# A change to a kernel

A Trainium2 kernel in raw Bass. Each change is traced through the code before it is run; then its result is given, and at the end why.

## The reference

~~~python
import numpy as np
import jax
import jax.numpy as jnp
def _softmax(x, axis=-1):
    return jax.nn.softmax(x, axis=axis)
def _gelu(x):
    return jax.nn.gelu(x, approximate=True)
def _silu(x):
    return jax.nn.silu(x)
def _sigmoid(x):
    return jax.nn.sigmoid(x)
def _layernorm(x, axis=-1, eps=1e-05):
    m = jnp.mean(x, axis=axis, keepdims=True)
    v = jnp.var(x, axis=axis, keepdims=True)
    return (x - m) / jnp.sqrt(v + eps)
def _scatter_add(tgt, idx, src, axis=0):
    return tgt.at[idx].add(src)
def _segment_sum(src, seg, n):
    return jax.ops.segment_sum(src, seg, n)
kernel_name = 'mk_gnn_resnorm_d1_gnn_r8_366a8a'
def setup_inputs(seed: int=0):
    np.random.seed(seed)
    _w = jnp.asarray
    def _rec_inputs():
        import jax
        import jax.numpy as jnp
        _gk = jax.random.key(seed)
        x = -0.0003713 + 1 * jax.random.normal(jax.random.fold_in(_gk, 1), (6250, 256), jnp.float32)
        src = jax.random.randint(jax.random.fold_in(_gk, 2), (200000,), 0, 6250, jnp.int32)
        dst = jnp.minimum((6250 * jax.random.uniform(jax.random.fold_in(_gk, 3), (200000,)) ** 2.0).astype(jnp.int32), 49999)
        _o = jnp.argsort(dst, stable=True)
        src = src[_o]
        dst = dst[_o]
        edge_attr_16 = -0.000153872 + 1.00011 * jax.random.normal(jax.random.fold_in(_gk, 11), (200000, 16), jnp.float32)
        edge_attr_4 = 0.0007022 + 0.999661 * jax.random.normal(jax.random.fold_in(_gk, 12), (200000, 4), jnp.float32)
        return (x, src, dst, edge_attr_16, edge_attr_4)
    x, src, dst, edge_attr_16, edge_attr_4 = _rec_inputs()
    def _L0_gnn_setup():
        import jax, jax.numpy as jnp
        import numpy as np
        N, E, C, R, HID = (6250, 62500, 64, 16, 64)
        key = jax.random.key(seed)
        ks = jax.random.split(key, 24)
        g = lambda k, shape, s=1.0: jax.random.normal(k, shape, dtype=jnp.float32) * s
        cs = C ** (-0.5)
        inp = {'h': g(ks[0], (N, 4 * C)), 'edge_index': jax.random.randint(ks[1], (2, E), 0, N), 'edge_sh': g(ks[2], (E, 4)), 'edge_rbf': g(ks[3], (E, R)), 'W_up0': g(ks[4], (C, C), cs), 'W_up1': g(ks[5], (C, C), cs), 'M1': g(ks[6], (R, HID), R ** (-0.5)), 'M2': g(ks[7], (HID, HID), HID ** (-0.5)), 'M3': g(ks[8], (HID, HID), HID ** (-0.5)), 'M4': g(ks[9], (HID, 4 * C), HID ** (-0.5)), 'W_lin0': g(ks[10], (C, C), cs), 'W_lin1': g(ks[11], (C, C), cs), 'Wsc0': g(ks[12], (C, C), cs), 'Wsc1': g(ks[13], (C, C), cs), 'Wc0': g(ks[14], (C, 5)), 'Wc1': g(ks[15], (C, 4)), 'WB0': g(ks[16], (C, C), cs), 'WB1': g(ks[17], (C, C), cs), 'gamma0': jnp.ones((C,), jnp.float32), 'beta0': jnp.zeros((C,), jnp.float32), 'gamma1': jnp.ones((C,), jnp.float32)}
        return inp
    _L0_gnn_all = _L0_gnn_setup()
    _L0_gnn_in = {k: v for k, v in _L0_gnn_all.items() if k in ('W_up0', 'W_up1', 'M1', 'M2', 'M3', 'M4', 'W_lin0', 'W_lin1', 'Wsc0', 'Wsc1', 'Wc0', 'Wc1', 'WB0', 'WB1', 'gamma0', 'beta0', 'gamma1')}
    del _L0_gnn_all
    return {'x': x, 'src': src, 'dst': dst, 'edge_attr_16': edge_attr_16, 'edge_attr_4': edge_attr_4, 'L0_gnn_W_up0': _L0_gnn_in['W_up0'], 'L0_gnn_W_up1': _L0_gnn_in['W_up1'], 'L0_gnn_M1': _L0_gnn_in['M1'], 'L0_gnn_M2': _L0_gnn_in['M2'], 'L0_gnn_M3': _L0_gnn_in['M3'], 'L0_gnn_M4': _L0_gnn_in['M4'], 'L0_gnn_W_lin0': _L0_gnn_in['W_lin0'], 'L0_gnn_W_lin1': _L0_gnn_in['W_lin1'], 'L0_gnn_Wsc0': _L0_gnn_in['Wsc0'], 'L0_gnn_Wsc1': _L0_gnn_in['Wsc1'], 'L0_gnn_Wc0': _L0_gnn_in['Wc0'], 'L0_gnn_Wc1': _L0_gnn_in['Wc1'], 'L0_gnn_WB0': _L0_gnn_in['WB0'], 'L0_gnn_WB1': _L0_gnn_in['WB1'], 'L0_gnn_gamma0': _L0_gnn_in['gamma0'], 'L0_gnn_beta0': _L0_gnn_in['beta0'], 'L0_gnn_gamma1': _L0_gnn_in['gamma1']}
def reference(x, src, dst, edge_attr_16, edge_attr_4, L0_gnn_W_up0, L0_gnn_W_up1, L0_gnn_M1, L0_gnn_M2, L0_gnn_M3, L0_gnn_M4, L0_gnn_W_lin0, L0_gnn_W_lin1, L0_gnn_Wsc0, L0_gnn_Wsc1, L0_gnn_Wc0, L0_gnn_Wc1, L0_gnn_WB0, L0_gnn_WB1, L0_gnn_gamma0, L0_gnn_beta0, L0_gnn_gamma1):
    import jax
    import jax.numpy as jnp
    def _L0_gnn_ref(h, edge_index, edge_sh, edge_rbf, W_up0, W_up1, M1, M2, M3, M4, W_lin0, W_lin1, Wsc0, Wsc1, Wc0, Wc1, WB0, WB1, gamma0, beta0, gamma1):
        import jax, jax.numpy as jnp
        import numpy as np
        N, E, C, R, HID = (6250, 62500, 64, 16, 64)
        n = h.shape[0]
        h0 = h[:, :C]
        h1 = h[:, C:].reshape(n, C, 3)
        up0 = h0 @ W_up0
        up1 = jnp.einsum('ncx,cd->ndx', h1, W_up1)
        r = jax.nn.silu(edge_rbf @ M1)
        r = jax.nn.silu(r @ M2)
        r = jax.nn.silu(r @ M3)
        tpw = (r @ M4).reshape(-1, 4, C)
        snd, rcv = (edge_index[0], edge_index[1])
        x0 = up0[snd]
        x1 = up1[snd]
        sh0 = edge_sh[:, 0]
        sh1 = edge_sh[:, 1:]
        inv3 = 1.0 / jnp.sqrt(jnp.float32(3.0))
        m0e = tpw[:, 0] * x0 * sh0[:, None] + tpw[:, 3] * jnp.einsum('ecx,ex->ec', x1, sh1) * inv3
        m1e = tpw[:, 1][:, :, None] * x0[:, :, None] * sh1[:, None, :] + tpw[:, 2][:, :, None] * x1 * sh0[:, None, None]
        msg0 = jax.ops.segment_sum(m0e, rcv, num_segments=n)
        msg1 = jax.ops.segment_sum(m1e, rcv, num_segments=n)
        A0 = msg0 @ W_lin0
        A1 = jnp.einsum('ncx,cd->ndx', msg1, W_lin1)
        sc0 = h0 @ Wsc0
        sc1 = jnp.einsum('ncx,cd->ndx', h1, Wsc1)
        vv = jnp.sum(A1 * A1, -1)
        B0 = Wc0[:, 0] * A0 + Wc0[:, 1] * A0 * A0 + Wc0[:, 2] * vv + Wc0[:, 3] * A0 ** 3 + Wc0[:, 4] * A0 * vv
        B1 = (Wc1[:, 0] + Wc1[:, 1] * A0 + Wc1[:, 2] * A0 * A0 + Wc1[:, 3] * vv)[..., None] * A1
        o0 = B0 @ WB0 + sc0
        o1 = jnp.einsum('ncx,cd->ndx', B1, WB1) + sc1
        eps = jnp.float32(1e-05)
        mu = jnp.mean(o0, 0)
        xc = o0 - mu
        var = jnp.mean(xc * xc, 0)
        n0 = xc * jax.lax.rsqrt(var + eps) * gamma0 + beta0
        nrm1 = jnp.mean(jnp.sum(o1 * o1, -1) / 3.0, 0)
        n1 = o1 * (jax.lax.rsqrt(nrm1 + eps) * gamma1)[None, :, None]
        return jnp.concatenate([n0, n1.reshape(n, 3 * C)], -1)
    edge_index = jnp.stack([src, dst])
    x = _layernorm(x + _L0_gnn_ref(x, edge_index, edge_attr_4, edge_attr_16, L0_gnn_W_up0, L0_gnn_W_up1, L0_gnn_M1, L0_gnn_M2, L0_gnn_M3, L0_gnn_M4, L0_gnn_W_lin0, L0_gnn_W_lin1, L0_gnn_Wsc0, L0_gnn_Wsc1, L0_gnn_Wc0, L0_gnn_Wc1, L0_gnn_WB0, L0_gnn_WB1, L0_gnn_gamma0, L0_gnn_beta0, L0_gnn_gamma1), axis=-1)
    return x
_drawn_inputs = setup_inputs
def setup_inputs(seed=0):
    import zlib
    import numpy as np
    out = dict(_drawn_inputs(seed))
    spreads = {'L0_gnn_gamma0': (1.0, 0.2), 'L0_gnn_beta0': (0.0, 0.1), 'L0_gnn_gamma1': (1.0, 0.2)}
    factors = {'L0_gnn_Wsc0': 8.0, 'L0_gnn_Wsc1': 8.0}
    for name, (base, spread) in spreads.items():
        noise = np.random.default_rng([zlib.crc32(name.encode()), seed]).standard_normal(out[name].shape)
        drawn = base * np.exp(spread * noise) if base else spread * noise
        out[name] = jnp.asarray(drawn.astype(out[name].dtype))
    for name, factor in factors.items():
        out[name] = (out[name] * factor).astype(out[name].dtype)
    return out
~~~

## The kernel

This version passes the check below. Parts that the changes do not touch are left out, as marked.

~~~python
from contextlib import ExitStack
import concourse.bass as bass
from concourse import mybir
from concourse.alu_op_type import AluOpType as ALU
ACT = mybir.ActivationFunctionType
AX = mybir.AxisListType
F32 = mybir.dt.float32
I32 = mybir.dt.int32
BF16 = mybir.dt.bfloat16
P = 128
C = 64
J = 4
F = J * C
TG = 8
GE = TG * P
SLOTS = 4
BANKS = 4
STRIP = P // BANKS
NEAR = 24
REACH = 88
# ... lines 21 to 27 stand in the diff
class Shapes:
    def __init__(self, nodes, edges):
        self.nodes = nodes
        self.edges = edges
        self.tiles = -(-(nodes + REACH) // (2 * P))
        self.half = self.tiles * P
# ... lines 34 to 37 left out
        self.full_tiles = -(-edges // P)
        self.dump = self.rows
# ... lines 40 to 46 stand in the diff
def strip_of(bank):
    return STRIP * (first_tile(bank) // 2)
# ... lines 49 to 60 left out
def at_least(engine, semaphore, value):
    if isinstance(value, int) and value <= 0:
        return
    engine.wait_ge(semaphore, value)
def clear(engine, passed):
    engine.sem_inc(passed, 1)
# ... lines 67 to 81 stand in the diff
    looped(1, first, False)
    unrolled(first)
    looped(first + 1, final, True)
# ... lines 85 to 91 stand in the diff
    with engine.Fori(2, groups // SLOTS - 1) as i:
        for u in range(SLOTS):
# ... lines 94 to 96 left out
def in_pairs(engine, step, count, begin=0):
    last = count // 2 - 2
# ... lines 99 to 106 left out
def slot_of(i, u, ahead=0):
    return i + (u + ahead) // SLOTS, (u + ahead) % SLOTS
def build(nc, x_cm, edges_in, hand_in, dst_pt, dst_rows, first_dst, rbf_in, w_up_dram, table_dram, out, sz):
    G = sz.groups
    with ExitStack() as top:
        def sem(name):
            return top.enter_context(nc.semaphore(name))
        def keep(name, shape, dt=F32):
            return top.enter_context(nc.sbuf_tensor(name, shape, dt))
        up_dram = nc.dram_tensor("up_rows", (sz.rows, F), F32, kind="Internal").ap()
# ... lines 117 to 123 stand in the diff
        parts = {}
        for name, width in WEIGHT_PARTS:
            parts[name] = table[:, at:at + width]
            at += width
        w_m4 = parts["w_m4"]
        eps_col = keep("eps_col", [P, 1])
        lane_row = keep("lane_row", [P, P])
        lane_col = keep("lane_col", [P, 1])
        rel = keep("rel", [P, sz.edge_tiles], BF16)
        strip_at = keep("strip_at", [P, G])
        base_i = keep("base_i", [P, G], I32)
        misfit = keep("misfit", [1, 1], I32)
        edges = [keep(f"edges{s}", [P, 5 * TG]) for s in range(SLOTS)]
        idx = [edges[s][:, 0:TG].bitcast(I32) for s in range(SLOTS)]
        sh = [edges[s][:, TG:5 * TG].rearrange("p (t k) -> p t k", t=TG) for s in range(SLOTS)]
        rbf_slots = keep("rbf", [P, 4 * P])
        rbf = [rbf_slots[32 * s:32 * (s + 1), :] for s in range(SLOTS)]
        loaded = [sem(f"loaded{s}") for s in range(SLOTS)]
        table_in = sem("table_in")
        def load_edges(sp, g, u):
            sp.dma_start(edges[u][:, :], edges_in[bass.ds(g * P, P), :]).then_inc(loaded[u], 16)
            sp.dma_start(rbf[u], rbf_in[bass.ds(g * 32, 32), :]).then_inc(loaded[u], 16)
        with ExitStack() as ctx:
            def sb(name, shape, dt=F32):
                return ctx.enter_context(nc.sbuf_tensor(name, shape, dt))
            CH = 2
            chunks = [range(t, min(t + CH, sz.tiles)) for t in range(0, sz.tiles, CH)]
# ... lines 151 to 164 left out
            up_ps = [[ctx.enter_context(nc.psum_tensor(f"up_ps{s}_{q}", [P, J, 2, C], F32))
# ... lines 166 to 169 left out
            x_in = [sem(f"p1_x_in{k}") for k in range(len(chunks))]
# ... lines 171 to 177 left out
            block = ctx.enter_context(nc.Block())
            @block.sync
# ... lines 180 to 187 stand in the diff
                sp.dma_start(first_i[:, :, :].rearrange("p j g -> p (j g)"),
                             first_dst.to_broadcast([P, BANKS * G])).then_inc(dst_in, 16)
                sp.dma_start(table[:, :], table_dram).then_inc(table_in, 16)
                for k in range(2, len(chunks)):
# ... lines 192 to 194 left out
                for s in range(2):
                    sp.wait_ge(up_out[s], 16 * ((len(chunks) + 1 - s) // 2))
            @block.gpsimd
            def _(pool):
                nc.gpsimd.memset(identity[:, :], 0.0).then_inc(patterns, 1)
                nc.gpsimd.iota(lane_row_i[:, :], [[1, P]], base=0, channel_multiplier=0).then_inc(patterns, 1)
                nc.gpsimd.iota(lane_col_i[:, :], [[0, 1]], base=0, channel_multiplier=1).then_inc(patterns, 1)
                pool.wait_ge(patterns, 3)
                nc.gpsimd.affine_select(out=identity[:, :], in_=identity[:, :], compare_op=ALU.not_equal,
                                        fill=1.0, base=0, pattern=[[-1, P]],
                                        channel_multiplier=1).then_inc(patterns, 1)
                nc.gpsimd.memset(sums[:, :, :], 0.0).then_inc(patterns, 1)
                pool.wait_ge(patterns, 5)
            @block.scalar
            def _(act):
                def project(k):
                    s = k % 2
                    at_least(act, up_out[s], 16 * (k // 2))
                    for q, t in enumerate(chunks[k]):
                        act.wait_ge(up_done, t + 1)
                        nc.scalar.activation(up_sb[s][:, q, :, :, :].rearrange("p h j c -> p j h c"),
                                             up_ps[s][q][:, :, :, :], ACT.Copy).then_inc(copied, 1)
                    act.wait_ge(copied, chunks[k].stop)
                    act.dma_start(
                        up_dram[2 * P * chunks[k].start:2 * P * chunks[k].stop, :].rearrange("(q p) f -> p q f", p=P),
                        up_sb[s][:, 0:len(chunks[k]), :, :, :].rearrange("p q h j c -> p (q h) (j c)"),
                    ).then_inc(up_out[s], 16)
                for k in range(len(chunks)):
                    project(k)
            @block.vector
            def _(dve):
# ... lines 226 to 230 left out
                for h in range(2):
                    cols = slice(h * C, (h + 1) * C)
# ... lines 233 to 291 left out
            def _(pe):
                pe.wait_ge(w_up_in, 16)
                def project(k):
                    s = k % 2
                    pe.wait_ge(x_in[k], 16)
                    if k >= 2:
# ... lines 298 to 304 stand in the diff
                    project(k)
                pe.wait_ge(far_made, 1)
                nc.tensor.matmul(count_ps[:, :], ones[:, :], far[:, 0:1], start=True, stop=True).then_inc(counted, 1)
# ... lines 308 to 318 stand in the diff
    G = sz.groups
    def full(g):
        return min(TG, max(0, sz.full_tiles - g * TG)) if isinstance(g, int) else TG
    def tiles_of(g, b):
        return min(2, max(0, full(g) - first_tile(b)))
    w_m1, w_m2, w_m3, w_m4 = parts["w_m1"], parts["w_m2"], parts["w_m3"], parts["w_m4"]
    with ExitStack() as ctx:
        def sb(name, shape, dt=F32):
            return ctx.enter_context(nc.sbuf_tensor("near_" + name, shape, dt))
        def ps(name, shape):
            return ctx.enter_context(nc.psum_tensor("near_" + name, shape, F32))
        def sem(name):
            return ctx.enter_context(nc.semaphore("near_" + name))
# ... lines 332 to 339 left out
        shift = [sb(f"shift{s}", [P, REACH]) for s in range(2)]
# ... lines 341 to 352 left out
        gathered = [sem(f"gathered{s}") for s in range(SLOTS)]
# ... lines 354 to 361 left out
            sem(f"{name}_cleared") for name in ("gathers", "loads", "fetches"))
        hand_idx_in, by_hand = sem("hand_idx_in"), [sem(f"by_hand{s}") for s in range(2)]
# ... lines 364 to 370 stand in the diff
                g = SLOTS * i + u
                if not (isinstance(g, int) and g < SLOTS):
                    at_least(sp, prod_done, BANKS * (g - SLOTS + 1))
                    clear(sp, loads_cleared)
                    load_edges(sp, g, u)
# ... lines 376 to 385 stand in the diff
                    clear(sp, fetches_cleared)
                begin, end = bundle(q)
                _loads, rows = nc.values_load_multi_w_load_instructions(
                    hand_idx[0:1, begin:end], engines=(mybir.EngineType.SP,), min_val=0, max_val=sz.rows - 1,
                    skip_runtime_bounds_check_because="sources are rows of x, as for the gathers")
                for p, row in zip(range(begin, end), rows):
                    sp.dma_start(X[SLOTS - 1][p:p + 1, TG, :],
                                 up_dram[bass.ds(row, 1), :]).then_inc(by_hand[q % 2], 16)
            with path.fast(sp):
                run_steps(sp, step, sz, 0)
                sp.wait_ge(added, G)
        @block.gpsimd
        def _(pool):
            def step(i, u, k, m, r):
                g = SLOTS * i + u
                pool.wait_ge(loaded[u], 16 * n_in * (i + 1))
                at_least(pool, prod_done, BANKS * (g - SLOTS + 1))
                clear(pool, gathers_cleared)
                for t in range(full(g) - in_hand(u, m, r)):
                    pool.indirect_dma_start(
                        out=X[u][:, t, :], out_offset=None, in_=up_dram[:, :],
                        in_offset=bass.IndirectOffsetOnAxis(ap=idx[u][:, t:t + 1], axis=0),
                    ).then_inc(gathered[u], 16)
            with path.fast(pool):
                run_steps(pool, step, sz, 0)
        @block.tensor
        def _(pe):
# ... lines 413 to 469 left out
            def step(i, u, k, m, r):
# ... lines 471 to 473 left out
                ahead = not (static and g + 1 >= G)
                here = not (static and g >= G)
# ... lines 476 to 509 left out
        def _(act):
# ... lines 511 to 521 left out
            def step(i, u, k, m, r):
                g = SLOTS * i + u
                static = isinstance(g, int)
                ni, nu = slot_of(i, u, 1)
                if not (static and g + 1 >= G):
                    silu(0, ni, nu)
                    silu(1, ni, nu)
                    silu(2, ni, nu)
                if not (static and not 1 <= g <= G):
                    copy_strips(g - 1, (u - 1) % 2)
                if k is not None and u == 0:
                    node.take(act, k, 0, tile_ps, k)
                if k is not None and u == SLOTS - 1:
                    node.give(act, k, 0, tile_ps)
# ... lines 536 to 545 left out
        def _(dve):
            def make_hot(g, i, u):
# ... lines 548 to 554 left out
                nc.vector.tensor_tensor(hot[u % 2][:, :, :, :],
                                        marks.unsqueeze(2).to_broadcast([P, TG, 4, NEAR]),
                                        sh[u][:, :, :].unsqueeze(3).to_broadcast([P, TG, 4, NEAR]),
                                        ALU.mult).then_inc(hot_done, 1)
            def make_shift(g, u):
                at_least(dve, shifted, g - 1)
                nc.vector.tensor_tensor(shift[u % 2][:, :], lanes,
                                        strip_at[:, bass.ds(g, 1)].to_broadcast([P, REACH]),
                                        ALU.is_equal).then_inc(shift_done, 1)
            def products(g, i, u, m, r, b):
                n = tiles_of(g, b)
                if n == 0:
# ... lines 567 to 574 stand in the diff
                    for s in range(2):
                        dve.wait_ge(by_hand[s], 16 * hand_rows[s] * (m + 1))
                dve.wait_ge(mm4, BANKS * g + b + 1)
                nc.vector.tensor_tensor(prod[u % 2][:, t, 0::7, :], tpw_ps[b][:, 0:n, 0::3, :],
                                        X[u][:, from_t, 0:C].unsqueeze(2).to_broadcast([P, n, 2, C]), ALU.mult)
# ... lines 580 to 585 left out
            def add_nodes(g):
                first = dve.value_load(base_i[0:1, bass.ds(g, 1)], min_val=0, max_val=sz.rows - REACH)
                here = sums[:, :, bass.ds(first, REACH)]
# ... lines 589 to 591 left out
            def step(i, u, k, m, r):
                g = SLOTS * i + u
                static = isinstance(g, int)
                here = not (static and g >= G)
# ... lines 596 to 622 left out
def edges_any(nc, block, path, sz, up_dram, sums_dram, dst_pt, dst_rows, load_edges, idx, sh, rbf, loaded, parts,
              lane_col, base_i, sums):
    G = sz.groups
# ... lines 626 to 629 left out
    with ExitStack() as ctx:
        def sb(name, shape, dt=F32):
            return ctx.enter_context(nc.sbuf_tensor("any_" + name, shape, dt))
        def ps(name, shape):
            return ctx.enter_context(nc.psum_tensor("any_" + name, shape, F32))
        def sem(name):
            return ctx.enter_context(nc.semaphore("any_" + name))
# ... lines 637 to 643 left out
        scaled = [sb(f"scaled{s}", [P, TG, 2, C]) for s in range(2)]
# ... lines 645 to 652 left out
        before = sb("before", [P, TG, P], BF16)
# ... lines 654 to 668 left out
        gathered = [sem(f"gathered{s}") for s in range(SLOTS)]
# ... lines 670 to 688 left out
        def _(sp):
            def step(i, u):
                g = SLOTS * i + u
                at_least(sp, msg_done, g - SLOTS + 1)
                if not (isinstance(g, int) and g < SLOTS):
                    load_edges(sp, g, u)
                at_least(sp, rank_step, 4 * (g - 2) + 1)
                sp.dma_start(drow_i[:, u % 2, :],
                             dst_rows[bass.ds(g, 1), :].to_broadcast([P, GE])).then_inc(drow_in[u % 2], 16)
            with path.general(sp):
                sp.dma_start(dst_i, dst_pt).then_inc(dst_in, 16)
                sp.wait_ge(zeros_made, 1)
                per = sz.sum_rows // P
                sp.dma_start(sums_dram.rearrange("(p r) f -> p r f", p=P),
                             zeros[:, :].unsqueeze(1).to_broadcast([P, per, F])).then_inc(zeroed, 16)
# ... lines 704 to 711 stand in the diff
                if not (static and g >= G):
                    pool.wait_ge(loaded[u], 16 * n_in * (i + 1))
                    at_least(pool, msg_done, g - SLOTS + 1)
                    clear(pool, gathers_cleared)
                    for t in range(TG):
# ... lines 717 to 719 left out
                        ).then_inc(gathered[u], 16)
# ... lines 721 to 744 left out
        def _(pe):
# ... lines 746 to 774 left out
            def step(i, u):
# ... lines 776 to 778 left out
                ahead = not (static and g + 1 >= G)
                here = not (static and g >= G)
# ... lines 781 to 800 left out
        def _(act):
            def silu(layer, i, u):
# ... lines 803 to 805 left out
                bank = hid_ps[(u + layer % 2) % 2]
# ... lines 807 to 839 left out
            def step(i, u):
# ... lines 841 to 843 left out
                ahead = not (static and g + 1 >= G)
                here = not (static and g >= G)
# ... lines 846 to 881 left out
        def _(dve):
            def make_hot(g, i, u):
                dve.wait_ge(drow_in[u % 2], 16 * (2 * i + u // 2 + 1))
                at_least(dve, summed, TG * (g - 1))
                here = rel[:, bass.ds(g * TG, TG)].unsqueeze(2).to_broadcast([P, TG, P])
# ... lines 887 to 928 left out
            def step(i, u):
# ... lines 930 to 933 left out
                ahead = not (static and g + 1 >= G)
# ... lines 935 to 965 left out
            with path.general(dve):
                nc.vector.memset(zeros[:, :], 0.0).then_inc(zeros_made, 1)
                dve.wait_ge(dst_in, 16)
                nc.vector.tensor_tensor(rel[:, :].rearrange("p (g t) -> p g t", t=TG),
                                        dst_i.rearrange("p (g t) -> p g t", t=TG),
                                        base_i[:, :].unsqueeze(2).to_broadcast([P, G, TG]),
                                        ALU.subtract).then_inc(rel_done, 1)
                nc.vector.tensor_copy(base_f[:, :], base_i[:, :]).then_inc(rel_done, 1)
                dve.wait_ge(rel_done, 2)
                dve.wait_ge(lower_made, 2)
# ... lines 976 to 981 stand in the diff
        def sem(name):
            return ctx.enter_context(nc.semaphore("collect_" + name))
        def ps(name, shape):
            return ctx.enter_context(nc.psum_tensor("collect_" + name, shape, F32))
        rows = [ctx.enter_context(nc.sbuf_tensor(f"collect_rows{s}", [P, F], F32)) for s in range(2)]
# ... lines 987 to 992 left out
        def _(sp):
            def load(i, s):
                n = 2 * i + s
                at_least(sp, turned, n - 1)
                sp.dma_start(rows[s][:, :], sums_dram[bass.ds(n * P, P), :]).then_inc(rows_in[s], 16)
            with path.general(sp):
                in_pairs(sp, load, tiles)
                sp.wait_ge(node.o_squared, sz.tiles)
        @block.tensor
        def _(pe):
            def turn(i, s):
                n = 2 * i + s
                pe.wait_ge(rows_in[s], 16 * (i + 1))
                at_least(pe, kept, n - 1)
                for b in range(2):
                    done = nc.tensor.transpose(turn_ps[s][:, b, :], rows[s][:, b * P:(b + 1) * P], identity[:, :])
                done.then_inc(turned, 1)
            with path.general(pe):
                in_pairs(pe, turn, tiles)
                pe.wait_ge(kept, tiles)
                for k in range(sz.tiles):
                    at_least(pe, node.o_squared, k)
                    node.linear(pe, k, 0, tile_ps)
                    node.back(pe, k, 0, tile_ps)
        @block.scalar
        def _(act):
            def keep(i, s):
                n = 2 * i + s
                act.wait_ge(turned, n + 1)
                nc.scalar.activation(sums[:, :, bass.ds(n * P, P)], turn_ps[s][:, :, :], ACT.Copy).then_inc(kept, 1)
            with path.general(act):
                in_pairs(act, keep, tiles)
                for k in range(sz.tiles):
                    node.take(act, k, 0, tile_ps, k)
                    node.give(act, k, 0, tile_ps)
        @block.vector
        def _(dve):
            with path.general(dve):
                for k in range(sz.tiles):
                    for part in range(9):
                        node.contract(dve, k, 0, acc[:, :], part)
                for k in range(sz.tiles):
                    node.add_up(dve, k)
class NodeWork:
    def __init__(self, nc, ctx, sz, x, sums, parts):
        def sb(name, shape):
            return ctx.enter_context(nc.sbuf_tensor("node_" + name, shape, F32))
        def sem(name):
            return ctx.enter_context(nc.semaphore("node_" + name))
        self.nc, self.sums = nc, sums
        self.x = x
        self.w_lin = parts["w_lin"].rearrange("p (v c) -> p v c", v=3)
        self.w_self, self.w_back = (parts[name].rearrange("p (v c) -> p v c", v=2) for name in ("w_self", "w_back"))
# ... lines 1046 to 1073 left out
    def contract(self, dve, k, s, acc, part):
        nc, step = self.nc, self.poly_step
# ... lines 1076 to 1103 left out
        if part == 6:
            dve.wait_ge(step, 7 * k + 6)
            nc.vector.scalar_tensor_tensor(out=acc, in0=vv, scalar=self.poly0[:, 4:5], in1=acc, op0=ALU.mult,
                                           op1=ALU.add).then_inc(step, 1)
        if part == 7:
            dve.wait_ge(step, 7 * k + 7)
            nc.vector.scalar_tensor_tensor(out=acc, in0=acc, scalar=self.poly0[:, 0:1], in1=a0, op0=ALU.add,
                                           op1=ALU.mult).then_inc(self.acc_done, 1)
        if part == 8:
            dve.wait_ge(self.acc_done, k + 1)
# ... lines 1114 to 1124 stand in the diff
        nc = self.nc
        act.wait_ge(self.o_done, k + 1)
        nc.scalar.activation(self.outputs(k), bank[:, :, :].rearrange("p (b e) n -> p b (e n)", b=2),
                             ACT.Copy).then_inc(self.o_out, 1)
        nc.scalar.activation(self.a_sq[s][:, :, :], bank[:, 1:4, :], ACT.Square,
                             accum_out=self.o1_squares[:, bass.ds(k, 1)]).then_inc(self.o_squared, 1)
    def add_up(self, dve, k):
        dve.wait_ge(self.o_out, k + 1)
        self.nc.vector.tensor_reduce(self.o0_sums[:, bass.ds(k, 1)], self.sums[:, 0, bass.ds(k * (2 * P), P)], AX.X,
                                     ALU.add).then_inc(self.o_summed, 1)
def finish(nc, block, sz, x, sums, out, identity, fold_halves, parts, eps_col, node):
    Q = 2
    batches = [range(t, min(t + Q, sz.tiles)) for t in range(0, sz.tiles, Q)]
# ... lines 1138 to 1140 left out
    with ExitStack() as ctx:
        def sb(name, shape, dt=F32):
            return ctx.enter_context(nc.sbuf_tensor("fin_" + name, shape, dt))
        def ps(name, shape):
            return ctx.enter_context(nc.psum_tensor("fin_" + name, shape, F32))
        def sem(name):
            return ctx.enter_context(nc.semaphore("fin_" + name))
# ... lines 1148 to 1151 left out
        mean = sb("mean", [P, 2])
        power = sb("power", [P, 2])
# ... lines 1154 to 1160 stand in the diff
        rs = [sb(f"rs{s}", [P, Q, 2]) for s in range(2)]
        nb = [sb(f"nb{s}", [P, Q, 2]) for s in range(2)]
        y = [sb(f"y{s}", [P, Q, 2, F]) for s in range(2)]
        z_ps = [[ps(f"z_ps{s}_{q}", [P, J, P]) for q in range(Q)] for s in range(2)]
# ... lines 1165 to 1167 left out
        gain_step = sem("gain_step")
        z_done, z_turned = sem("z_done"), sem("z_turned")
        bn_step, mv_done, sd_done = sem("bn_step"), sem("mv_done"), sem("sd_done")
# ... lines 1171 to 1181 stand in the diff
                s = m % 2
                sp.wait_ge(y_done, tiles.stop)
                sp.dma_start(out[2 * P * tiles.start:2 * P * tiles.stop, :].rearrange("(a p) f -> p a f", p=P),
                             y[s][:, 0:len(tiles), :, :].rearrange("p q h f -> p (q h) f")).then_inc(y_out[s], 16)
            for s in range(2):
                sp.wait_ge(y_out[s], 16 * ((len(batches) + 1 - s) // 2))
        @block.tensor
        def _(pe):
# ... lines 1190 to 1194 left out
            pe.wait_ge(mean_done, 1)
            nc.tensor.matmul(stat_ps[:, 1:4], fold_halves[:, :], total[:, 1:4], start=True,
# ... lines 1197 to 1207 stand in the diff
        def _(act):
            nc.scalar.activation(unused[:, :], eps_col[:, 0:1], ACT.Sqrt)
            act.wait_ge(mean_done, 1)
            nc.scalar.activation(squares[:, 0:whole * P].rearrange("p (t n) -> p t n", n=P), o[:, 0, 0:whole, 0, :],
                                 ACT.Square, bias=mean[:, 1:2], accum_out=total[:, 1:2]).then_inc(squares_done, 1)
# ... lines 1213 to 1221 left out
            nc.scalar.activation(root[:, :], power[:, :], ACT.Sqrt, bias=eps_col[:, 0:1]).then_inc(root_done, 1)
            for m, tiles in enumerate(batches):
                s, used = m % 2, len(tiles)
                act.wait_ge(mv_done, 2 * tiles.stop)
                nc.scalar.activation(sd[s][:, 0:used, :], mv[s][:, 0:used, :, 1], ACT.Sqrt,
                                     bias=eps_col[:, 0:1]).then_inc(sd_done, 1)
                act.wait_ge(nb_done, m + 1)
# ... lines 1229 to 1238 stand in the diff
            dve.wait_ge(node.o_summed, sz.tiles)
            dve.wait_ge(node.o_squared, sz.tiles)
            nc.vector.tensor_reduce(total[:, 0:1], node.o0_sums[:, :], AX.X, ALU.add).then_inc(total0, 1)
            nc.vector.tensor_reduce(total[:, 3:4], node.o1_squares[:, :], AX.X, ALU.add)
# ... lines 1243 to 1245 left out
            nc.vector.tensor_scalar(mean[:, 1:2], stat_ps[:, 0:1], -1.0 / nodes, None, ALU.mult).then_inc(mean_done, 1)
# ... lines 1247 to 1250 left out
            nc.vector.tensor_scalar(power[:, 0:1], power[:, 0:1], 1.0 / nodes, None, ALU.mult).then_inc(power_done, 1)
            dve.wait_ge(root_done, 1)
            nc.vector.reciprocal(gain[:, 0:2], root[:, :]).then_inc(gain_step, 1)
            dve.wait_ge(gain_step, 1)
            nc.vector.tensor_tensor(gain[:, 2:3], gain[:, 0:1], affine[:, 0:1], ALU.mult)
            nc.vector.tensor_tensor(gain[:, 3:4], gain[:, 1:2], affine[:, 2:3], ALU.mult).then_inc(gain_step, 1)
            dve.wait_ge(gain_step, 2)
            nc.vector.tensor_tensor(shift[:, 0:1], mean[:, 1:2], gain[:, 2:3], ALU.mult).then_inc(gain_step, 1)
# ... lines 1259 to 1283 stand in the diff
                for q, t in enumerate(tiles):
                    dve.wait_ge(z_turned, t + 1)
                    for h in range(2):
                        nc.vector.bn_stats(bn[s][:, q, h, :],
                                           z_ps[s][q][:, :, h * C:(h + 1) * C]).then_inc(bn_step, 1)
# ... lines 1289 to 1293 left out
            def scales(m):
                tiles, s = batches[m], m % 2
                used = len(tiles)
                dve.wait_ge(sd_done, m + 1)
                at_least(dve, y_done, tiles.start - Q)
                nc.vector.reciprocal(rs[s][:, 0:used, :], sd[s][:, 0:used, :]).then_inc(rs_done, 1)
                dve.wait_ge(rs_done, m + 1)
# ... lines 1301 to 1316 stand in the diff
        both = np.zeros((2 * m.shape[0], 2 * m.shape[1]), m.dtype)
        both[:m.shape[0], :m.shape[1]] = m
# ... lines 1319 to 1329 left out
    parts = {
        "w_lin": w_lin, "w_self": scalar_vector("Wsc"), "w_back": scalar_vector("WB"),
        "w_m1": np.tile(two_blocks(w["M1"]), (SLOTS, 1)),
        "w_m2": two_blocks(w["M2"]), "w_m3": two_blocks(w["M3"]), "w_m4": two_blocks(m4),
        "poly0": np.tile(w["Wc0"], (2, 1)), "poly1": np.tile(w["Wc1"], (2, 1)), "affine": np.tile(affine, (2, 1)),
    }
    return scalar_vector("W_up"), np.concatenate([parts[name] for name, _width in WEIGHT_PARTS], axis=1)
def kernel(x, src, dst, edge_attr_16, edge_attr_4, **layer):
# ... lines 1338 to 1340 left out
    x, src, dst, rbf, sh = (np.asarray(v) for v in (x, src, dst, edge_attr_16, edge_attr_4))
    sz = Shapes(x.shape[0], src.shape[0])
# ... lines 1343 to 1349 stand in the diff
    rbf_p = np.pad(rbf, ((0, more), (0, 0))).reshape(sz.groups, 2, 4 * P, 16)
    arrays = {
        "x_cm": x_cm,
# ... lines 1353 to 1359 stand in the diff
        "rbf_in": rbf_p.transpose(0, 1, 3, 2).reshape(sz.groups * 32, 4 * P),
    }
    arrays["w_up"], arrays["table"] = lay_out_weights(
        {name.removeprefix("L0_gnn_"): np.asarray(v) for name, v in layer.items()})
# ... lines 1364 to 1366 left out
           for name, a in arrays.items()}
    out = nc.dram_tensor("out_dram", (sz.rows, F), F32, kind="ExternalOutput").ap()
# ... lines 1369 to 1372 stand in the diff
~~~

## The check

Each version is built for the chip and then run in the instruction-level simulator with its race detector on. The run must end, and the outputs must be finite and agree with the reference within bounds. A version can fail by a data race, a semaphore race, a deadlock, NaN or inf, wrong values, a read of memory that it has not written, or a refusal by the build. The simulator fills memory that was never written with NaN and refuses most reads of bytes that still belong to an earlier tile.

## Change 1, to the kernel above

~~~diff
--- before.py
+++ after.py
@@ -21,7 +21,8 @@
 OWN_DOTS = 2
 EPS = 1e-5
 LATE = 2
-BUNDLES = 7
+TURN = 3
+BUNDLES = SLOTS * TURN - 2
 WEIGHT_PARTS = (("w_lin", 9 * C), ("w_self", 2 * P), ("w_back", 2 * P), ("w_m1", P), ("w_m2", P), ("w_m3", P),
                 ("w_m4", 2 * F), ("poly0", 5), ("poly1", 4), ("affine", 3))
 WEIGHT_COLUMNS = sum(width for _name, width in WEIGHT_PARTS)
@@ -40,7 +41,7 @@
         self.sum_rows = self.rows + P
         self.rounds = self.groups // SLOTS
         self.early = self.tiles - LATE
-        self.hand_tiles = self.rounds // 2
+        self.hand_tiles = self.rounds // TURN
         self.node_from = self.rounds - self.early
 def first_tile(bank):
     return 4 * (bank % 2) + 2 * (bank // 2)
@@ -67,15 +68,15 @@
 def bundle(q):
     return q * P // BUNDLES, (q + 1) * P // BUNDLES
 def run_steps(engine, step, sz, extra):
-    first, final = sz.node_from // 2, (sz.rounds - 1) // 2
+    first, final = sz.node_from // TURN, (sz.rounds - 1) // TURN
     def unrolled(m):
-        for i in range(2 * m, min(2 * m + 2, sz.rounds)):
+        for i in range(TURN * m, min(TURN * m + TURN, sz.rounds)):
             for u in range(SLOTS):
-                step(i, u, i - sz.node_from if i >= sz.node_from else None, m, i % 2)
+                step(i, u, i - sz.node_from if i >= sz.node_from else None, m, i % TURN)
     def looped(begin, end, nodes):
         with engine.Fori(begin, end) as m:
-            for r in range(2):
-                i = 2 * m + r
+            for r in range(TURN):
+                i = TURN * m + r
                 for u in range(SLOTS):
                     step(i, u, i - sz.node_from if nodes else None, m, r)
     unrolled(0)
@@ -85,7 +86,7 @@
     unrolled(final)
     for g in range(sz.groups, sz.groups + extra):
         i = g // SLOTS
-        step(i, g % SLOTS, None, i // 2, i % 2)
+        step(i, g % SLOTS, None, i // TURN, i % TURN)
 def run_groups(engine, step, groups, extra):
     for g in range(2 * SLOTS):
         step(g // SLOTS, g % SLOTS)
@@ -117,7 +118,7 @@
         sums_dram = nc.dram_tensor("message_sums", (sz.sum_rows, F), F32, kind="Internal").ap()
         identity = keep("identity", [P, P])
         fold_halves = keep("fold_halves", [P, P])
-        x = keep("x", [P, J, sz.half])
+        x = keep("x", [P, sz.tiles, J, P])
         sums = keep("sums", [P, 2, sz.rows])
         table = keep("table", [P, WEIGHT_COLUMNS])
         at = 0
@@ -180,8 +181,9 @@
             def _(sp):
                 sp.dma_start(w_up[:, :, :].rearrange("p v c -> p (v c)"), w_up_dram).then_inc(w_up_in, 16)
                 def load(k):
-                    at = slice(chunks[k].start * P, chunks[k].stop * P)
-                    sp.dma_start(x[:, :, at], x_cm[:, :, at]).then_inc(x_in[k], 16)
+                    at = slice(chunks[k].start, chunks[k].stop)
+                    sp.dma_start(x[:, at, :, :].rearrange("p t j n -> p (t j n)"),
+                                 x_cm[:, at.start * F * 2:at.stop * F * 2]).then_inc(x_in[k], 16)
                 load(0)
                 load(1)
                 sp.dma_start(dst_i[:, :], dst_pt).then_inc(dst_in, 16)
@@ -298,7 +300,7 @@
                         pe.wait_ge(copied, chunks[k - 2].stop)
                     for q, t in enumerate(chunks[k]):
                         for j in range(J):
-                            last = nc.tensor.matmul(up_ps[s][q][:, j, :, :], x[:, j, t * P:(t + 1) * P],
+                            last = nc.tensor.matmul(up_ps[s][q][:, j, :, :], x[:, t, j, :],
                                                     w_up[:, min(j, 1), :], start=True, stop=True)
                         last.then_inc(up_done, 1)
                 for k in range(len(chunks)):
@@ -308,11 +310,12 @@
         with nc.Block() as block:
             path = Path(misfit)
             node = NodeWork(nc, top, sz, x, sums, parts)
+            any_pool = edges_any(nc, block, path, sz, up_dram, sums_dram, dst_pt, dst_rows, load_edges, idx, sh, rbf,
+                                 loaded, parts, lane_col, base_i, sums)
+            collect(nc, block, path, sz, sums_dram, identity, sums, node)
             edges_near(nc, block, path, sz, up_dram, hand_in, load_edges, idx, sh, rbf, loaded, parts, lane_row, rel, strip_at,
                        base_i, sums, node)
-            edges_any(nc, block, path, sz, up_dram, sums_dram, dst_pt, dst_rows, load_edges, idx, sh, rbf, loaded,
-                      parts, lane_col, base_i, sums)
-            collect(nc, block, path, sz, sums_dram, identity, sums, node)
+            block.gpsimd(any_pool)
             finish(nc, block, sz, x, sums, out, identity, fold_halves, parts, eps_col, node)
 def edges_near(nc, block, path, sz, up_dram, hand_in, load_edges, idx, sh, rbf, loaded, parts, lane_row, rel, strip_at, base_i,
                sums, node):
@@ -364,7 +367,7 @@
         n_in = 2
         hand_rows = [sum(bundle(q)[1] - bundle(q)[0] for q in range(s, BUNDLES, 2)) for s in range(2)]
         def in_hand(u, m, r):
-            return r == 1 and u == SLOTS - 1 and not (isinstance(m, int) and m >= sz.hand_tiles)
+            return r == TURN - 1 and u == SLOTS - 1 and not (isinstance(m, int) and m >= sz.hand_tiles)
         @block.sync
         def _(sp):
             def step(i, u, k, m, r):
@@ -376,10 +379,10 @@
                 phase = SLOTS * r + u
                 if phase == 2 and not (isinstance(m, int) and m >= sz.hand_tiles):
                     sp.dma_start(hand_idx[:, :], hand_in[bass.ds(m, 1), :]).then_inc(hand_idx_in, 16)
-                if phase >= 3 and not (isinstance(m, int) and m >= sz.hand_tiles):
-                    fetch_rows(m, phase - 3)
-                if phase < 2 and not (isinstance(m, int) and m < 1):
-                    fetch_rows(m - 1, phase + 5)
+                if phase >= SLOTS - 1 and not (isinstance(m, int) and m >= sz.hand_tiles):
+                    fetch_rows(m, phase - SLOTS + 1)
+                if phase == 0 and not (isinstance(m, int) and m < 1):
+                    fetch_rows(m - 1, BUNDLES - 1)
             def fetch_rows(n, q):
                 if q == 0:
                     sp.wait_ge(hand_idx_in, 16 * (n + 1))
@@ -567,8 +570,8 @@
                     return
                 t = from_t = slice(first_tile(b), first_tile(b) + n)
                 if b == 0:
-                    pair = 2 * TG - 1 if u == SLOTS - 1 else 2 * TG
-                    dve.wait_ge(gathered[u], 16 * (pair * m + TG * r + full(g) - in_hand(u, m, r)))
+                    turn = TG * TURN - (u == SLOTS - 1)
+                    dve.wait_ge(gathered[u], 16 * (turn * m + TG * r + full(g) - in_hand(u, m, r)))
                     at_least(dve, summed, g - 1)
                 if b == BANKS - 1 and in_hand(u, m, r):
                     from_t = slice(TG - 2, TG + 1, 2)
@@ -704,8 +707,7 @@
                 sp.wait_ge(rel_done, 1)
                 run_groups(sp, step, G, 0)
                 sp.wait_ge(scattered, 16 * G * TG)
-        @block.gpsimd
-        def _(pool):
+        def pool_body(pool):
             def step(i, u):
                 g = SLOTS * i + u
                 static = isinstance(g, int)
@@ -976,6 +978,7 @@
                 sum_first(0, 0)
                 sum_last(0, 0)
                 run_groups(dve, step, G, 0)
+        return pool_body
 def collect(nc, block, path, sz, sums_dram, identity, sums, node):
     tiles = sz.rows // P
     with ExitStack() as ctx:
@@ -1114,11 +1117,11 @@
             nc.vector.scalar_tensor_tensor(out=self.b[s][:, 0, :], in0=vv, scalar=self.poly0[:, 2:3], in1=acc,
                                            op0=ALU.mult, op1=ALU.add).then_inc(self.b_done, 1)
     def back(self, pe, k, s, bank):
-        nc, here, b = self.nc, self.x[:, :, bass.ds(k * P, P)], self.b[s]
+        nc, here, b = self.nc, self.x[:, bass.ds(k, 1), :, :], self.b[s]
         pe.wait_ge(self.b_done, 2 * k + 2)
-        nc.tensor.matmul(bank[:, 0, :], self.w_self[:, 0, :], here[:, 0, :], start=True, stop=False)
+        nc.tensor.matmul(bank[:, 0, :], self.w_self[:, 0, :], here[:, 0, 0, :], start=True, stop=False)
         nc.tensor.matmul(bank[:, 0, :], self.w_back[:, 0, :], b[:, 0, :], start=False, stop=True)
-        nc.tensor.matmul(bank[:, 1:4, :], self.w_self[:, 1, :], here[:, 1:4, :], start=True, stop=False)
+        nc.tensor.matmul(bank[:, 1:4, :], self.w_self[:, 1, :], here[:, 0, 1:4, :], start=True, stop=False)
         nc.tensor.matmul(bank[:, 1:4, :], self.w_back[:, 1, :], b[:, 1:4, :], start=False,
                          stop=True).then_inc(self.o_done, 1)
     def give(self, act, k, s, bank):
@@ -1154,7 +1157,7 @@
         root = sb("root", [P, 2])
         gain = sb("gain", [P, 4])
         shift = sb("shift", [P, 2])
-        z = [sb(f"z{s}", [P, J, Q * P]) for s in range(2)]
+        z = [sb(f"z{s}", [P, Q, J, P]) for s in range(2)]
         bn = [sb(f"bn{s}", [P, Q, 2, 6]) for s in range(2)]
         mv = [sb(f"mv{s}", [P, Q, 2, 2]) for s in range(2)]
         sd = [sb(f"sd{s}", [P, Q, 2]) for s in range(2)]
@@ -1171,11 +1174,8 @@
         rs_done, nb_done = sem("rs_done"), sem("nb_done")
         moments_cleared = sem("moments_cleared")
         y_done = sem("y_done")
+        scaled, scalars_done = sem("scaled"), sem("scalars_done")
         y_out = [sem(f"y_out{s}") for s in range(2)]
-        def features(row, bank, h):
-            cols = slice(h * C, (h + 1) * C)
-            return ((row[:, 0:C], bank[:, 0, cols]),
-                    (row[:, C:F].rearrange("p (c k) -> p k c", k=3), bank[:, 1:4, cols]))
         @block.sync
         def _(sp):
             for m, tiles in enumerate(batches):
@@ -1197,11 +1197,12 @@
                              stop=True).then_inc(folded, 1)
             for m, tiles in enumerate(batches):
                 s = m % 2
-                pe.wait_ge(z_done, 2 * (m + 1) + tiles.stop)
+                pe.wait_ge(scalars_done, m + 1)
+                pe.wait_ge(z_done, 2 * (m + 1))
                 for q, t in enumerate(tiles):
                     at_least(pe, y_done, t - 2 * Q + 1)
                     for j in range(J):
-                        last = nc.tensor.transpose(z_ps[s][q][:, j, :], z[s][:, j, q * P:(q + 1) * P],
+                        last = nc.tensor.transpose(z_ps[s][q][:, j, :], z[s][:, q, j, :],
                                                    identity[:, :])
                     last.then_inc(z_turned, 1)
         @block.scalar
@@ -1229,10 +1230,21 @@
                 at_least(act, y_out[s], 16 * (m // 2))
                 for q in range(used):
                     for h in range(2):
-                        for to, frm in features(y[s][:, q, h, :], z_ps[s][q], h):
-                            last = nc.scalar.activation(to, frm, ACT.Identity, bias=nb[s][:, q, h:h + 1],
-                                                        scale=rs[s][:, q, h:h + 1])
+                        last = nc.scalar.activation(y[s][:, q, h, :].rearrange("p (j c) -> p j c", j=J),
+                                                    z_ps[s][q][:, :, h * C:(h + 1) * C], ACT.Identity,
+                                                    bias=nb[s][:, q, h:h + 1], scale=rs[s][:, q, h:h + 1])
                     last.then_inc(y_done, 1)
+        @block.gpsimd
+        def _(pool):
+            pool.wait_ge(gain_step, 4)
+            for m, tiles in enumerate(batches):
+                s, of = m % 2, slice(tiles.start, tiles.stop)
+                to = z[s][:, 0:len(tiles), 0, :]
+                at_least(pool, z_turned, tiles.start - Q)
+                nc.gpsimd.tensor_scalar(to, o[:, 0, of, 0, :], gain[:, 2:3], shift[:, 1:2], ALU.mult,
+                                        ALU.add).then_inc(scaled, 1)
+                pool.wait_ge(scaled, m + 1)
+                nc.gpsimd.tensor_tensor(to, to, x[:, of, 0, :], ALU.add).then_inc(scalars_done, 1)
         @block.vector
         def _(dve):
             nodes = float(sz.nodes)
@@ -1259,25 +1271,18 @@
             dve.wait_ge(gain_step, 3)
             nc.vector.tensor_tensor(shift[:, 1:2], shift[:, 0:1], affine[:, 1:2], ALU.add).then_inc(gain_step, 1)
             dve.wait_ge(gain_step, 4)
-            nc.vector.tensor_scalar(x[:, 0, :], x[:, 0, :], shift[:, 1:2], None, ALU.add).then_inc(gain_step, 1)
-            dve.wait_ge(gain_step, 5)
-            def residual(m, vectors):
+            def residual(m):
                 tiles, s = batches[m], m % 2
                 at_least(dve, z_turned, tiles.start - Q)
-                at = slice(tiles.start * P, tiles.stop * P)
                 of = slice(tiles.start, tiles.stop)
-                to = z[s][:, :, 0:len(tiles) * P].rearrange("p j (t n) -> p j t n", n=P)
-                more = x[:, :, at].rearrange("p j (t n) -> p j t n", n=P)
-                if not vectors:
-                    nc.vector.scalar_tensor_tensor(out=to[:, 0, :, :], in0=o[:, 0, of, 0, :], scalar=gain[:, 2:3],
-                                                   in1=more[:, 0, :, :], op0=ALU.mult, op1=ALU.add).then_inc(z_done, 1)
-                    return
-                nc.vector.scalar_tensor_tensor(out=to[:, 1, :, :], in0=o[:, 0, of, 1, :], scalar=gain[:, 3:4],
-                                               in1=more[:, 1, :, :], op0=ALU.mult, op1=ALU.add).then_inc(z_done, 1)
-                for q, t in enumerate(tiles):
-                    nc.vector.scalar_tensor_tensor(out=to[:, 2:4, q, :], in0=o[:, 1, t, :, :], scalar=gain[:, 3:4],
-                                                   in1=more[:, 2:4, q, :], op0=ALU.mult,
-                                                   op1=ALU.add).then_inc(z_done, 1)
+                used = len(tiles)
+                nc.vector.scalar_tensor_tensor(out=z[s][:, 0:used, 1, :], in0=o[:, 0, of, 1, :], scalar=gain[:, 3:4],
+                                               in1=x[:, of, 1, :], op0=ALU.mult, op1=ALU.add).then_inc(z_done, 1)
+                nc.vector.scalar_tensor_tensor(
+                    out=z[s][:, 0:used, 2:4, :].rearrange("p t j n -> p t (j n)"),
+                    in0=o[:, 1, of, :, :].rearrange("p t e n -> p t (e n)"), scalar=gain[:, 3:4],
+                    in1=x[:, of, 2:4, :].rearrange("p t j n -> p t (j n)"), op0=ALU.mult,
+                    op1=ALU.add).then_inc(z_done, 1)
             def moments(m):
                 tiles, s = batches[m], m % 2
                 at_least(dve, sd_done, m - 1)
@@ -1301,16 +1306,13 @@
                 nc.vector.scalar_tensor_tensor(out=nb[s][:, 0:used, :], in0=mv[s][:, 0:used, :, 0], scalar=-1.0,
                                                in1=rs[s][:, 0:used, :], op0=ALU.mult, op1=ALU.mult).then_inc(nb_done, 1)
             for m in range(2):
-                residual(m, False)
-                residual(m, True)
+                residual(m)
             for m in range(len(batches)):
                 ahead = m + 2 < len(batches)
                 moments(m)
-                if ahead:
-                    residual(m + 2, False)
                 scales(m)
                 if ahead:
-                    residual(m + 2, True)
+                    residual(m + 2)
 def lay_out_weights(w):
     import numpy as np
     def two_blocks(m):
@@ -1343,7 +1345,7 @@
     more = sz.padded_edges - sz.edges
     xp = np.pad(x, ((0, sz.rows - sz.nodes), (0, 0)))
     comps = np.concatenate([xp[:, None, :C], xp[:, C:].reshape(sz.rows, C, 3).transpose(0, 2, 1)], axis=1)
-    x_cm = comps.reshape(sz.tiles, 2, P, J, C).transpose(1, 4, 3, 0, 2).reshape(P, J, sz.half)
+    x_cm = comps.reshape(sz.tiles, 2, P, J, C).transpose(1, 4, 0, 3, 2).reshape(P, sz.tiles * J * P)
     src_p = np.pad(src, (0, more), mode="edge").reshape(sz.groups, TG, P)
     dst_p = np.pad(dst, (0, more), mode="edge").reshape(sz.groups, TG, P)
     sh_p = np.pad(sh, ((0, more), (0, 0))).reshape(sz.groups, TG, P, 4)
@@ -1353,7 +1355,7 @@
         "edges_in": np.concatenate([
             np.ascontiguousarray(src_p.transpose(0, 2, 1), np.int32).view(np.float32).reshape(sz.groups * P, TG),
             sh_p.transpose(0, 2, 1, 3).reshape(sz.groups * P, TG * 4)], axis=1),
-        "hand_in": src_p[2 * SLOTS - 1::2 * SLOTS, TG - 1, :],
+        "hand_in": src_p[TURN * SLOTS - 1::TURN * SLOTS, TG - 1, :],
         "dst_pt": dst_p.transpose(2, 0, 1).reshape(P, sz.edge_tiles),
         "dst_rows": dst_p.reshape(sz.groups, GE),
         "first_dst": dst_p[:, 0::TG // BANKS, 0].T.reshape(1, BANKS * sz.groups),
@@ -1369,4 +1371,5 @@
     build(nc, aps["x_cm"], aps["edges_in"], aps["hand_in"], aps["dst_pt"], aps["dst_rows"], aps["first_dst"],
           aps["rbf_in"], aps["w_up"], aps["table"], out, sz)
     result = run(nc, [{name + "_dram": a for name, a in arrays.items()}], core_ids=[0])
-    return result.results[0]["out_dram"][:sz.nodes]
+    y = result.results[0]["out_dram"][:sz.nodes].reshape(sz.nodes, J, C)
+    return np.concatenate([y[:, 0], y[:, 1:].transpose(0, 2, 1).reshape(sz.nodes, 3 * C)], axis=1)
~~~

### Trace

1. The hunks in order.
- Constants: `TURN = 3`, `BUNDLES` 7 to 10; `hand_tiles` becomes `rounds // TURN`.
- `run_steps`: turns of three rounds instead of two, with `m` and `r` to match.
- `x` becomes `[P, tiles, J, P]`, with its load, the projection matmul and `back` re-indexed.
- `build`: `edges_any` and `collect` are emitted before `edges_near`, and the general Pool body comes after it through `block.gpsimd(any_pool)`.
- Sync fetch phases, `in_hand` and the `gathered` count follow `TURN`.
- `finish`: `z` is `[P, Q, J, P]`; component 0 moves to a new gpsimd body with `scaled` and `scalars_done`; `z_done` is two per batch; ACT writes component-major `y`.
- Host: `x_cm`, `hand_in` and the returned array are reordered.

2. Loop ranges. `tiles` = ceil(6338/256) = 25. 200000 edges give `full_tiles` = 1563, so 196 groups of eight tiles and `rounds` = 49. `early` = 23 and `node_from` = 26. Then `first` = 8 and `final` = 16. `unrolled(0)` covers rounds 0 to 2, the first loop rounds 3 to 23, `unrolled(8)` rounds 24 to 26 (with k = 0 at 26), the second loop rounds 27 to 47, and `unrolled(16)` round 48 with k = 22. Every round runs once and k covers 0 to 22. Symbolic groups end at 191, where `full` is truly 8; group 195 is static with 1563 − 1560 = 3 tiles. The extra steps pass integer `m` = 16 and `r` = 1.

3. Hand tiles. `hand_tiles` = 16, and `src_p[11::12]` takes groups 11 to 191, which is 16 rows. For turn m, phases 3 to 11 issue bundles 0 to 8 and phase 0 of the next turn issues bundle 9. The last one, m = 15, is issued at round 48, u = 0, because that line tests only `m < 1`. The bundle edges are 0, 12, 25, 38, 51, 64, 76, 89, 102, 115, 128; even and odd bundles hold 64 rows each, as `hand_rows` computes from the same function.

4. Can bundle 0 of turn m overwrite `X[3][:, TG, :]` while group 12m−1 still reads it? At phase 3, g = 12m+3, and `at_least(sp, prod_done, BANKS * (g - SLOTS + 1))` waits for 48m, which is every bank through group 12m−1. That closes the write-after-read, and also keeps early counts of a later turn out of `by_hand`. Can bundle 9 deadlock? Phase 0 of the next turn has g = 12m+12 and waits for groups through 12m+8, while its reader is group 12m+11. No cycle.

5. Does the `hand_idx` reload hit indices still needed? Bundle 9 is read at phase 0 by SP register loads, and the reload is issued at phase 2 from the same sequencer, with another step between them. Bundle 0 of the new turn waits `16 * (n + 1)`.

6. `gathered`. Slot 3 gets 8, 8, 7 gathers a turn, total 23, and `turn` = 24 − 1. At r = 2 the wait is 23m + 16 + 7 = 23m + 23. At group 195 it is 368 + 3. Other slots use 24m. For bank 3, `slice(TG - 2, TG + 1, 2)` picks tiles 6 and 8, which matches the skipped gather of tile 7.

7. `x`. The host transposes to (h, c, t, j, n), so partition h·64+c holds t·512 + j·128 + n. The load slices columns by `F * 2` = 512 per tile and merges contiguous dims. The last chunk has one tile. `x[:, t, j, :]` is a `[128, 128]` operand; `here[:, 0, 1:4, :]` is `[128, 3, 128]`, matching `bank[:, 1:4, :]`. The bytes per partition stay 25·512·4 = 51200.

8. Emission order. `return pool_body` leaves the `with`, so the general Pool code is emitted after its tensors leave scope. Might those bytes now belong to near tensors when used? The near and general bodies are under `path.fast` and `path.general`, alternatives chosen by `misfit`; the overlap already existed between them. The body of `Path` and the treatment of a handle after scope exit are not printed. The closure names (`msg_done`, `gathered`, `n_in`) stay bound.

9. The new Pool body. Both operations read and write only SBUF in fp32, and the two pointer scalars share a dtype. PSUM, which the Trainium skill's PSUM page denies to GpSimd, is not touched. `gain_step` gets increments after reciprocal, the gain pair, the shift product and the shift add, so 4 means `gain` and `shift[:, 1:2]` are written. The add reads what `tensor_scalar` wrote, and `pool.wait_ge(scaled, m + 1)` stands between, as the skill asks for consecutive Pool instructions when cores differ.

10. Who orders `o` and `x` before Pool? DVE's waits on `node.o_summed` and `node.o_squared` precede the gain chain, and `add_up` itself waits `o_out`; `x` loads were awaited by PE through `x_in[k]`, far upstream of those. The removed in-place write to `x` leaves it read-only, so its `gain_step` 5 wait is not needed. The value is o·gain + shift + x, the same sum.

11. `z` reuse. Batch m starts at tile 2m, and both Pool and DVE wait `z_turned` ≥ 2m − 2, the end of batch m−2. DVE and Pool write disjoint components. PE waits `scalars_done` ≥ m+1 and `z_done` ≥ 2(m+1); each `residual` increments twice. For batch 12, one tile, the counts are 13 and 26. `(j n)` and `(e n)` merge contiguous runs of 256, and shapes agree at `[P, used, 256]`.

12. Deadlock in the finish: DVE issues residuals 0 and 1, then moments(m), scales(m), residual(m+2). Residual(m+2) needs batch m turned, already required by moments(m). PE for tile t needs `y_done` ≥ t − 3, supplied from batch m−2, whose `nb` precedes. Pool waits only on `z_turned`. No cycle.

13. Output. ACT writes `[P, 4, 64]` from `[P, 4, 64]` once per half, and `last.then_inc(y_done, 1)` remains once per tile. The host takes (n, 4, 64), keeps row 0 and transposes the other three to c-major, k-minor, restoring the reference order. Layer statistics do not depend on feature order.

14. Weighing. No fault follows from the printed lines. The riskiest new access is Pool's in-place add on `z`, closed by `scaled`, with `scalars_done` covering PE. What stays uncertain is the late-emitted Pool body and the larger loop bodies' register use, neither of which shows a failure. The forecast is a pass.

Verdict before the run: it passes the check (chance of passing: 80 in 100).

### Result

The version passed the check. It also gave the right result on a Trainium2 chip.

## Why change 1 passed

A near version gave wrong values:

~~~text
output 0 (6250, 256): relative error 3.519e-02 (under 2e-2 is asked for); farthest at (210, 0): 3.582754611968994 for -2.053439140319824
~~~

From that version to this one:

~~~diff
--- before.py
+++ after.py
@@ -1356,5 +1356,5 @@
             np.ascontiguousarray(src_p.transpose(0, 2, 1), np.int32).view(np.float32).reshape(sz.groups * P, TG),
             sh_p.transpose(0, 2, 1, 3).reshape(sz.groups * P, TG * 4)], axis=1),
-        "hand_in": src_p[2 * SLOTS - 1::2 * SLOTS, TG - 1, :],
+        "hand_in": src_p[TURN * SLOTS - 1::TURN * SLOTS, TG - 1, :],
         "dst_pt": dst_p.transpose(2, 0, 1).reshape(P, sz.edge_tiles),
         "dst_rows": dst_p.reshape(sz.groups, GE),
~~~

The easiest place to break was the agreement between host and kernel on which group's sources are in row m of `hand_in`. The kernel fetches row m with `hand_in[bass.ds(m, 1), :]`. `in_hand` leaves out the gather of tile 7 only at `r == TURN - 1 and u == SLOTS - 1`, which is group 12m + 11. The host's `src_p[TURN * SLOTS - 1::TURN * SLOTS, TG - 1, :]` starts at 11 and steps by 12, so its 16 rows are groups 11 to 191, one for each of the `hand_tiles` = 16 turns. That rule comes from the code.

The near version kept `2 * SLOTS - 1::2 * SLOTS`, so row m held group 8m + 7. The two agree only at m = -1, so all 16 turns fetched another group's sources. The array then has 24 rows, so rows 0 to 15 exist, the indices are valid nodes, and every semaphore count is unchanged. Nothing could refuse or stall: 16 × 128 = 2048 edges simply took features from wrong nodes. The message fits, with finite values, relative error 3.519e-02, and `3.582754611968994 for -2.053439140319824` at (210, 0). That node 210 receives one of those edges is likely; the message does not say. How the near version would do on a chip is not run.

The trace in hindsight. The forecast was right. Step 3 decided it: `src_p[11::12]` takes groups 11 to 191, 16 rows for 16 turns, exactly the line the near version lacks. Step 6 supports it by matching the skipped tile 7. No step's conclusion is false, but step 12's "Pool waits only on `z_turned`" is not exact: Pool also waits for `gain_step` at 4 and for its own `scaled`, as step 9 says, and neither wait closes a cycle. Step 14 ranked the Pool add on `z` as the riskiest access, while the near run points at step 3's line. Step 8 rests partly on what is not printed: the body of `Path`, the overlap of near and general tensors, and the use of a tensor after its `with` ends. The result settles step 14's doubts about the late-emitted Pool body and the larger loops for this build and this input, on the simulator and the chip.

To carry over. When a loop's period changes, recompute with numbers every host-side slice that feeds it (start, step and row count) against the group the kernel reads at each trip; a stale stride whose rows all exist gives only wrong values.
